# A change to a kernel

A Trainium2 kernel in raw Bass. Each change is traced through the code before it is run; then its result is given, and at the end why.

## The inputs

From the reference program:

~~~python
kernel_name = 'mk_flamingo_gated_d4_seqx_r8_a27d3c'
~~~

The reference program's inputs, by name, type and shape:

~~~text
x: float32 [32, 128, 128]
ctx_1024: float32 [32, 128, 128]
mask_BxSxS2_ff0: float32 [32, 128, 128]
mask_BxS2_ik0: int32 [32, 128]
g_xattn: float32 [4]
g_ffn: float32 [4]
L0_xattn_wq: float32 [128, 128]
L0_xattn_bq: float32 [128]
L0_xattn_wk: float32 [128, 128]
L0_xattn_bk: float32 [128]
L0_xattn_wv: float32 [128, 128]
L0_xattn_bv: float32 [128]
L0_xattn_wo: float32 [128, 128]
L0_xattn_bo: float32 [128]
L0_ffn_w1: float32 [512, 128]
L0_ffn_w2: float32 [128, 512]
L1_ffn_w_gate: float32 [512, 128]
L1_ffn_w_up: float32 [512, 128]
L1_ffn_w_down: float32 [128, 512]
L2_xattn_w_q: float32 [128, 128]
L2_xattn_w_kv: float32 [128, 16]
L2_xattn_w_concat: float32 [128, 128]
L2_ffn_switch_w: float32 [128, 8]
L2_ffn_switch_b: float32 [8]
L2_ffn_w1: float32 [8, 128, 512]
L2_ffn_b1: float32 [8, 512]
L2_ffn_w2: float32 [8, 512, 128]
L2_ffn_b2: float32 [8, 128]
L3_xattn_WQ: float32 [128, 128]
L3_xattn_WK: float32 [128, 128]
L3_xattn_WV: float32 [128, 128]
L3_xattn_WO: float32 [128, 128]
L3_ffn_W_exp: float32 [128, 512]
L3_ffn_b_exp: float32 [512]
L3_ffn_up_weights: float32 [9, 256, 2, 2]
L3_ffn_up_bias: float32 [512]
L3_ffn_down_weights: float32 [9, 256, 2, 2]
L3_ffn_W_con: float32 [512, 128]
L3_ffn_b_con: float32 [128]
L3_ffn_down_bias: float32 [128]
~~~

## The kernel

This version passes the check below. Parts that the changes do not touch are left out, as marked.

~~~python
from contextlib import ExitStack
import concourse.bass as bass
from concourse import mybir
ALU = mybir.AluOpType
ACT = mybir.ActivationFunctionType
AX = mybir.AxisListType
F32 = mybir.dt.float32
BF16 = mybir.dt.bfloat16
F16 = mybir.dt.float16
I32 = mybir.dt.int32
P = 128
NT = 32
# ... lines 13 to 17 left out
NQ = NT // QT
NP = NT // 2
HID = 512
NC = HID // P
NE = 8
# ... lines 23 to 29 left out
PART_ROWS = (NE + 1) * REGION
# ... lines 31 to 47 left out
LAST_PHASE = "F3"
ORDER = ["L0", "F0", "L1", "F1", "L2", "F2", "L3", "F3"]
def gated_layers(nc, A, out, q_scratch, v_scratch, o_scratch, slot_in, slot_out):
    phases = ORDER[:ORDER.index(LAST_PHASE) + 1]
    ctx = ExitStack()
    with ctx:
# ... lines 54 to 103 left out
        switch_w = sb("switch_w", [P, NE])
        switch_b = sb("switch_b", [P, NE])
# ... lines 106 to 126 left out
        con_nat = early[:, 0:HID].rearrange("p (n d) -> p n d", d=P)
        moe_w2 = sb("moe_w2", [P, NE, NC, P])
        con_bias = sb("con_bias", [P, 2, P])
# ... lines 130 to 132 left out
        up_row = sb("up_row", [1, HID])
        w_down = sb("w_down", [P, NC, P])
        quant_src = [bf_up[:, i // 2, i % 2, :] for i in range(4)] + [w_down[:, :, :].rearrange("p c d -> p (c d)")]
# ... lines 136 to 200 left out
        gate = sb("gate", [P, NT])
# ... lines 202 to 219 left out
        def shared_name(name):
            phase, _, signal = name.partition("_")
            if phase in ("a", "L1", "F3") and signal in ("xn", "xt", "xe"):
                return "tile_" + signal, {"a": 0, "L1": NQ, "F3": NQ + NT}[phase]
# ... lines 224 to 229 left out
            if name in ("a_qp", "F3_hp"):
                return "tile_proj", (phase == "F3") * 2 * NQ
            if phase in ("F0", "F1"):
                return "bit_" + signal, (phase == "F1" and signal != "hm") * NT
            return name, 0
        def S(name):
            name = shared_name(name)[0]
            if name not in s:
                s[name] = sem(name)
            return s[name]
# ... lines 240 to 246 left out
        def live(u, n=NT):
            return not isinstance(u, int) or 0 <= u < n
        def each_tile(eng, body, lead=1, tail=1, n=NT, loop_from=LOOP_FROM):
            for t in range(-lead, loop_from):
                body(t, t % 2)
            loop_to = n - max(2, 2 * ((lead + 1) // 2))
            with eng.Fori(loop_from, loop_to - 1, 2) as i:
                body(i, 0)
                body(i + 1, 1)
            for t in range(loop_to, n + tail):
                body(t, t % 2)
        def tile_of(buf, t):
            return buf[:, bass.ds(t * P, P)]
        def column(buf, t):
# ... lines 261 to 267 stand in the diff
        NORMS = {"F0": 0, "L1": NT, "F1": 2 * NT, "L2": 3 * NT, "L3": 4 * NT, "F3": 5 * NT}
        SIZES_FROM, SCALES_IN, QUANTISED_FROM = 9, 15, 17
        CON_AT, DOWN_FROM = 9, 12
        TENSOR_BETWEEN = {12: range(-X_LEAD, -5), 13: (-5,), 14: (-4, -3)}
        SCALAR_BETWEEN = {11: range(-X_LEAD, -6), 12: (-6, -5), 13: (-4, -3)}
        R_XT, R_HOT, R_RANK, R_ROW = 7, 10, 11, 12
        ROUTE_BEFORE = {-2: NT + 2, 5: NT + 3, 6: NT + 4, 7: NT + 5, 8: NT + 6, 9: NT + 7, 11: NT + 8}
        SECOND_TABLE_FROM, TRANSPOSED_AT, MASKS_FROM = 12, 13, 16
        RETURN_FROM = 30
        LAST_HEAD = {NS - 10: range(-X_LEAD, -6), NS - 6: (-6,), NS - 5: (-5,), NS - 4: (-4,), NS - 3: (-3,)}
        def first_of(quad_no):
            return quad_no % (NQ // PARTS) == 0
        def slots_before(part, i):
            return (part * NS_PART - i + OUT_RING - 1) // OUT_RING
# ... lines 282 to 285 left out
        def iterations(layer):
            return range(-1 - PROJECT if layer == "L0" else -X_LEAD, NT + (R_ROW - QT + 1 if layer == "L2" else ATT[layer]["lag"]))
        def quad_done(t, after):
            return (t - after) // QT if (t - after) % QT == 0 and 0 <= (t - after) // QT < NQ else None
# ... lines 290 to 294 left out
        def xt_bank(layer, u):
            return bank[5 if layer == "F0" and u < 3 else 6]
        def rows_in(slot):
            way, n = slot % WAYS, slot // WAYS
            return (f"q_out_slot_in{way}" if way < 2 else f"st_v_slot_in{way - 2}"), 16 * (NQ // 2 + n)
        def weights_in(slot):
            way, n = slot % WAYS, slot // WAYS
            return ((f"L0_oo_slot_w{way}", 16 * (NT // 2 + n)) if way < 2 else
                    (f"L0_v_slot_w{way - 2}", 16 * (NQ // 2 + n)))
        def rows_out(slot):
            return f"G_back{slot % OUT_RING}", 16 * (slot // OUT_RING)
        def bit_pairs(layer):
            return NP if layer == "F1" else 0
# ... lines 308 to 312 left out
        def _(sp):
            tok = "b s d -> s b d"
            def layer0_weight(i, name):
                sp.dma_start(l0_nat[:, i, :], A[name]).then_inc(S("w_l0"), 16)
            def chunk_load(c):
                first, last = CHUNKS[c]
                b, columns = slice(QT * first, QT * last), slice(QT * first * P, QT * last * P)
                sp.dma_start(x[:, columns].rearrange("p (b d) -> p b d", d=P),
                             A["x"][b].rearrange(tok)).then_inc(S(f"chunk_in{c}"), 16)
                if c == 0:
                    layer0_weight(2, "L0_xattn_wv")
                    layer0_weight(1, "L0_xattn_wk")
                    layer0_weight(3, "L0_xattn_wo")
                sp.dma_start(context[:, columns].rearrange("p (b d) -> p b d", d=P),
                             A["ctx_1024"][b].rearrange(tok)).then_inc(S(f"ctx_in_o_back{c}"), 16)
            layer0_weight(0, "L0_xattn_wq")
            for c in range(4):
# ... lines 330 to 345 stand in the diff
                                 A["L2_xattn_w_kv"][:, i * DH:(i + 1) * DH].unsqueeze(1).broadcast_to([P, NH, DH])
                                 ).then_inc(S("w_att"), 16)
                sp.dma_start(l2_wo[:, :], A["L2_xattn_w_concat"]).then_inc(S("w_att"), 16)
                sp.dma_start(l3_wq[:, :], A["L3_xattn_WQ"]).then_inc(S("w_att"), 16)
                sp.dma_start(l3_wkv[:, 0, :], A["L3_xattn_WK"]).then_inc(S("w_att"), 16)
                sp.dma_start(l3_wkv[:, 1, :], A["L3_xattn_WV"]).then_inc(S("w_att"), 16)
# ... lines 352 to 362 stand in the diff
                    u = t - 2
                    if live(u):
                        wait(sp, "t_on", u + 1)
                        sp.dma_start(o_scratch[u].rearrange("h i d -> i h d"),
                                     o_tok[:, u % 2, :].rearrange("i (h d) -> i h d", d=DH)
                                     ).then_inc(S(f"L0_oo_slot_w{u % 2}"), 16)
                    u = t - 3
                    if live(u):
                        wait(sp, f"L0_oo_slot_w{u % 2}", 16 * (u // 2 + 1))
                        past(sp, "t_ot", u - 3)
                        sp.dma_start(o_back[:, u % 4, :], o_scratch[u].rearrange("h (r c) d -> (h r) (c d)", r=8)
                                     ).then_inc(S(f"ctx_in_o_back{u % 4}"), 16)
                    c = quad(t, 8)
# ... lines 376 to 379 left out
                    if c is not None:
                        past(sp, "t_xt", c - 1)
                        sp.wait_ge(S(f"q_out_slot_in{c % 2}"), 16 * (c // 2 + 1))
# ... lines 383 to 386 left out
                    if c is not None:
                        past(sp, "t_pv", 2 * (QT * c - QT))
                        sp.wait_ge(S(f"st_v_slot_in{c % 2}"), 16 * (c // 2 + 1))
                        sp.dma_start(vals[:, c % 2 * QT:c % 2 * QT + QT, :, 0:DH].rearrange("k j h d -> k (j h) d"),
                                     v_scratch[QT * c:QT * c + QT].rearrange("u h i d -> i (u h) d")
                                     ).then_inc(S(f"L0_v_slot_w{c % 2}"), 16)
                    c = t + PROJECT
                    if live(c, NQ):
                        rows = slice(QT * c, QT * c + QT)
                        for n, (scratch, stage, name) in enumerate(((q_scratch, stage_q, "q_out_slot_in"),
                                                                    (v_scratch, stage_v, "st_v_slot_in"))):
                            sp.wait_ge(S("a_qv"), 2 * c + n + 1)
                            past(sp, f"{name}{c % 2}", 16 * (c // 2))
# ... lines 400 to 408 stand in the diff
            sp.wait_ge(S("wq_ready"), 5)
            sp.dma_start(bf_up[:, 0, 0, :], A["L3_ffn_W_exp"]).then_inc(S("w_f3"), 16)
# ... lines 411 to 416 stand in the diff
                for first, last, of in ((0, NE, slice(0, NE)), (NE, NE + 1, slice(NE - 1, NE))):
                    table = expert_w[first:last]
                    sp.dma_start(table[:, :, 0:HID], A["L2_ffn_w1"][of]).then_inc(S("w_table"), 16)
                    sp.dma_start(table[:, :, HID + NC:HID + BW],
                                 A["L2_ffn_b2"][of].unsqueeze(1).broadcast_to([last - first, P, P])
                                 ).then_inc(S("w_table"), 16)
                    for e in range(first, last):
                        sp.dma_start(expert_w[e, :, HID:HID + NC],
                                     A["L2_ffn_b1"][min(e, NE - 1)].rearrange("(c p) -> p c", p=P),
                                     allow_slow_non_contiguous=True).then_inc(S("w_table"), 16)
                sp.wait_ge(S("zero_set"), 1)
                n = ROWS // P // NE
                for i in range(NE):
                    sp.dma_start(expert_rows[i * n * P:(i + 1) * n * P, :].rearrange("(r p) d -> p r d", p=P),
                                 over_blocks(zeros[:, :], n)).then_inc(S("zeroed"), 16)
            if "L2" in phases:
                sp.wait_ge(S("L1_pv"), NT)
            if "F2" in phases:
# ... lines 435 to 445 left out
                for s_no in range(NS):
# ... lines 447 to 457 left out
                    row = sp.value_load(row_int[0:1, s_no:s_no + 1], min_val=part * PART_ROWS,
                                        max_val=(part + 1) * PART_ROWS - P)
                    sp.dma_start(slot_x[:, s_no % RING, :], expert_rows[bass.ds(row, P), :]
# ... lines 461 to 464 left out
                    sp.dma_start(weight_ring[:, s_no % WEIGHT_RING, :],
                                 expert_w[bass.ds(row // REGION - part * (NE + 1), 1)].rearrange("e d f -> (e d) f")
                                 ).then_inc(S(name), 16)
                returned_rows(1)
            done = {"L0": "L0_res", "F0": "F0_res", "L1": "L1_res", "F1": "F1_res", "L2": "L2_res",
                    "F2": "B_res", "L3": "L3_res", "F3": "F3_res"}[LAST_PHASE]
            before = 0
            if LAST_PHASE in ("L0", "L2", "L3"):
                done, before = "t_res", NT * ATT[LAST_PHASE]["number"]
# ... lines 474 to 482 left out
        def _(pool):
# ... lines 484 to 548 left out
            pool.wait_ge(S("a_xn"), NQ)
# ... lines 550 to 552 left out
            def butterfly_weights(n):
                src = A["L3_ffn_down_weights"][STAGES - 1 - n] if n < STAGES else A["L3_ffn_up_weights"][n - STAGES]
                pool.dma_start(bf_w[:, n % 2, :],
                               src.rearrange("k i j -> (k i j)").unsqueeze(0).broadcast_to([P, 1024])
                               ).then_inc(S(f"bf_in{n % 2}"), 16)
            def butterfly_step(k):
# ... lines 559 to 575 left out
                if i < 4:
                    c = i if up else (0, 2, 1, 3)[i]
                    weight = wv[:, c].unsqueeze(1).broadcast_to([P, 2, HID // 2 // w_n, w_n]) if up else wv[:, c]
# ... lines 579 to 597 left out
                pool.tensor_copy(rows[:, :, 1, :], left).then_inc(S("t_na"), 1)
                pool.wait_ge(S("t_na"), done + 3)
                pool.tensor_tensor(rows[:, :, 2, :], left, rows[:, :, 1, :], ALU.subtract).then_inc(S("t_na"), 1)
            n_butterfly = 0
            def butterfly_steps(n, last_stage):
                nonlocal n_butterfly
                for _ in range(n):
                    if n_butterfly < 6 * last_stage:
                        butterfly_step(n_butterfly)
                        n_butterfly += 1
            def down_begins():
                for i in range(2):
                    pool.wait_ge(S(f"q_out_slot_in{i}"), 16 * NQ // 2)
# ... lines 611 to 617 stand in the diff
                butterfly_weights(STAGES)
                butterfly_weights(STAGES + 1)
            def beside_last_attention():
                for v in range(NT):
                    split_maxima(2 * NT, v)
                    if v == 7:
                        norms(6 * NT, 16, 24, keep_scale=True)
                    elif v == 12:
                        norms(6 * NT, 24, NT, keep_scale=True)
                    elif v == 18:
                        norms(7 * NT, 0, 8)
                    elif v > 10:
                        butterfly_steps(3, 2 * STAGES)
                norms(7 * NT, 8, 24)
                norms(7 * NT, 24, NT)
            def quantised_weight(i, operation):
                own, inverse = quant_src[i], quant_inv[:, i:i + 1]
                if i == 0:
                    pool.wait_ge(S("wscale"), 1)
                if operation == 0:
                    link(pool.tensor_scalar(own, own, inverse, MAGIC, ALU.mult, ALU.add))
                elif operation == 1:
                    link(pool.tensor_scalar(own, own, -MAGIC, 1.0, ALU.add, ALU.mult))
# ... lines 641 to 648 stand in the diff
                    pool.wait_ge(S("con_T"), 1)
                if v >= DOWN_FROM:
                    butterfly_steps(3, STAGES)
                if 0 <= v - QUANTISED_FROM < 15:
                    quantised_weight(*divmod(v - QUANTISED_FROM, 3))
            for first, last in ((0, 8), (8, 24), (24, NT)):
                norms(NT, first, last)
            def rounded_F1(stats_before):
                pairs, steps = bit_pairs("F1"), NP + 2
                for j in range(-4, NP):
                    u, v = j + 4, j + 2
                    inv = small[:, j % 2, 8:12]
                    if live(u, NP) or live(v, NP):
                        pool.wait_ge(S("bit_inv"), steps + j + 5)
                    if live(u, NP):
# ... lines 664 to 669 left out
                    if j >= 3 and j % 4 == 3 and j < NP - 1:
# ... lines 671 to 685 left out
            if "F2" in phases:
# ... lines 687 to 693 left out
                def rows_of_quad(c):
                    pool.wait_ge(S("R_cnt"), c + 1)
                    first = starts_0[:, c // (NQ // PARTS), :] if first_of(c) else starts[:, QT, :]
# ... lines 697 to 701 left out
                    if first_of(c + 1):
                        link(pool.tensor_copy(ends[:, c // (NQ // PARTS), :], starts[:, QT, :]))
# ... lines 704 to 716 left out
                for c in range(NQ):
                    norm_of_quad(c)
                    if 1 <= c < NQ - 1:
                        rows_of_quad(c - 1)
                        scatter(c - 1)
                for s_no in range(NS):
# ... lines 723 to 728 left out
                    if s_no == 3:
                        rows_of_quad(NQ - 2)
                    elif s_no == 5:
                        scatter(NQ - 2)
                    elif s_no == 7:
                        rows_of_quad(NQ - 1)
                    elif s_no == 9:
                        scatter(NQ - 1)
# ... lines 737 to 753 left out
        def _(act):
            def row(name):
                return A[name].unsqueeze(0).broadcast_to([P, A[name].shape[0]])
            act.dma_start(gates[:, 0:4], row("g_xattn")).then_inc(S("gates_in"), 16)
            act.dma_start(gates[:, 4:8], row("g_ffn")).then_inc(S("gates_in"), 16)
            act.dma_start(bq_row[:, :], row("L0_xattn_bq")).then_inc(S("bias_in"), 16)
            act.dma_start(bv_row[:, :], row("L0_xattn_bv")).then_inc(S("bias_in"), 16)
            act.dma_start(bo_row[:, :], row("L0_xattn_bo")).then_inc(S("bias_in"), 16)
            act.dma_start(bk_row[:, :], row("L0_xattn_bk")).then_inc(S("bias_in"), 16)
            act.wait_ge(S("gates_in"), 32)
            act.activation(tgate[:, :], gates[:, :], ACT.Tanh).then_inc(S("tgate"), 1)
            def project(c):
                n = c + 1
                if live(n, NQ):
# ... lines 768 to 774 left out
                if live(c, NQ):
# ... lines 776 to 778 left out
                    if c < NQ // 2:
                        act.activation(contextT[:, QT * P * c:QT * P * (c + 1)], bank[2 + c % 2], ACT.Copy
                                       ).then_inc(S("a_ctxT"), 1)
            def attention(layer):
                number, own, lag = ATT[layer]["number"], layer != "L0", ATT[layer]["lag"]
                tiles, quads = number * NT, number * NQ
                own_quads = quads - NQ
                if not own:
                    act.wait_ge(S("one_head"), 1)
                def quad_bank(c):
                    return bank[2] if layer == "L2" and c == 0 else bank[5]
# ... lines 790 to 808 left out
                def iteration(t):
# ... lines 810 to 840 left out
                    u, w = t - lag, t - R_XT
                    if layer == "L2" and live(w):
# ... lines 843 to 847 left out
                    if layer == "L2" and live(w):
# ... lines 849 to 878 left out
            def bit_ffn(layer, gated, steps, next_iteration=None):
                pairs = bit_pairs(layer)
                for j in steps:
                    u = j + 3
                    if live(u, NP):
                        for r in range(2):
                            act.wait_ge(S("bit_hp"), 2 * (pairs + u) + r + 1)
                            if gated:
                                past(act, "bit_hm", 2 * (u - 1) + r + 1)
                                g = act.activation(bit_gate[:, r, :], bank[2 * r], ACT.Silu,
                                                   scale=small[:, u % 2, 12 + r:13 + r])
                            else:
                                past(act, "bit_ht", pairs + u - 1)
                                g = act.activation(bit_hid[:, 2 * (u % 2) + r, :], bank[2 * (u % 2) + r], ACT.Gelu,
                                                   scale=small[:, u % 2, 12 + r:13 + r])
                            g.then_inc(S("bit_ge"), 1)
                    u = j + 5
                    if live(u, NP):
                        past(act, "bit_qx", pairs + u - 1)
                        act.wait_ge(S("norms"), NORMS[layer] + 2 * u + 2)
                        for n in (2 * u, 2 * u + 1):
                            m = act.activation(xn_quad[:, n % 4, :], tile_of(x, n), ACT.Identity,
                                               bias=shift[:, n:n + 1], scale=rstd[:, n:n + 1])
                        m.then_inc(S("bit_xn"), 1)
                    u = j + 4
                    if live(u, NP):
                        act.wait_ge(S("bit_xt"), pairs + u + 1)
                        past(act, "bit_hp", 2 * (pairs + u - 1))
                        act.activation(xqT_bf[:, u % 2, :], xt_bank(layer, u).bitcast(F16)[:, 0:2 * P], ACT.Copy,
                                       bias=-HALF_ZERO).then_inc(S("bit_xe"), 1)
                    v = j + 2
                    if live(v, NP):
                        act.wait_ge(S("bit_ht"), pairs + v + 1)
                        past(act, "bit_yp", pairs + v - 1)
                        act.activation(bit_hidT[:, v % 2, :], bank[4 + v % 2].bitcast(F16)[:, 0:2 * HID], ACT.Copy,
                                       bias=-HALF_ZERO).then_inc(S("bit_he"), 1)
                    if next_iteration is not None and j in SCALAR_BETWEEN:
                        if j == min(SCALAR_BETWEEN):
                            act.wait_ge(S("bit_qx"), 2 * NP)
                        for t in SCALAR_BETWEEN[j]:
                            next_iteration(t)
# ... lines 920 to 927 stand in the diff
                        wait(act, "L1_xt", t + 4)
                        wait(act, "L1_sp", t + 2)
                        act.activation(xnT[:, 1 - p, :], bank[1 - p][:, 0:P], ACT.Copy).then_inc(S("L1_xe"), 1)
                    if live(t + 1):
                        wait(act, "L1_nm", t + 2)
                        wait(act, "L1_tp", t)
                        wait(act, "L1_r", 2 * t)
                        act.activation(hid2[:, 1 - p, 0:P], hid[:, 1 - p, 0:P], ACT.Exp,
                                       bias=small[:, 1 - p, 0:1],
                                       accum_out=small[:, 1 - p, 1:2]).then_inc(S("L1_ex"), 1)
                    if live(t):
                        wait(act, "L1_tp", t + 1)
                        wait(act, "L1_pv", t - 1)
                        act.activation(oT[:, p, :], bank[4 + p][:, 0:P], ACT.Copy).then_inc(S("L1_te"), 1)
                each_tile(act, l1, lead=3)
            if "F1" in phases:
                iteration = attention("L2")
                bit_ffn("F1", True, range(-5, NP), iteration)
            if "L2" in phases:
                for t in range(-2, NT + 2):
                    iteration(t)
            if "F2" in phases:
                last_iteration = attention("L3")
                def routing_weights(part):
                    at = slice(part * NT_PART, (part + 1) * NT_PART)
                    act.wait_ge(S("R_hot"), (part + 1) * NQ // PARTS)
# ... lines 954 to 974 left out
            if "L3" in phases:
# ... lines 976 to 979 left out
            if "F3" in phases:
# ... lines 981 to 996 left out
        def _(pe):
# ... lines 998 to 1005 left out
            def project(c):
                n = c + 1
                if live(n, NQ):
# ... lines 1009 to 1017 left out
                if live(c, NQ):
# ... lines 1019 to 1027 left out
                        m = pe.matmul(bank[7][:, j * P:(j + 1) * P], tile_of(contextT, QT * c + j),
                                      l0_T[:, 2, :], start=True, stop=True)
                    m.then_inc(S("a_qp"), 1)
                if c == 0:
                    for j in range(QT):
                        m = pe.matmul(bank[6][:, j * P:(j + 1) * P], tile_of(contextT, j), l0_T[:, 1, :],
                                      start=True, stop=True)
                    m.then_inc(S("t_kp"), 1)
            def attention(layer):
                number, own = ATT[layer]["number"], layer != "L0"
                lag, masked = ATT[layer]["lag"], layer == "L3"
                tiles, quads = number * NT, number * NQ
                own_tiles, own_quads = tiles - NT, quads - NQ
                pe.wait_ge(S("pool_set"), SET_VALS)
                pe.wait_ge(S("fut"), 5)
                if own:
                    pe.wait_ge(S("w_att"), 16 * 8)
                def quad_bank(c):
                    return bank[2] if layer == "L2" and c == 0 else bank[5]
                wq, wk, wv, wo = {
                    "L0": (None, l0_T[:, 1, :], None, l0_T[:, 3, :]),
                    "L2": (l2_wq[:, :], l2_wkv[:, 0, :], l2_wkv[:, 1, :], l2_wo[:, :]),
                    "L3": (l3_wq[:, :], l3_wkv[:, 0, :], l3_wkv[:, 1, :], l3_wo[:, :])}[layer]
                def group(buf, u, g):
                    at = slice(u % QT * P, u % QT * P + P)
                    rows = slice(HR * g, HR * g + HR)
                    return buf[rows, u // QT % 2, at] if len(buf.shape) == 3 else buf[rows, u // QT % 2, :, at]
                def pair_of_scores(u, g, v, f):
                    if live(u):
                        pe.wait_ge(S("t_q23"), 2 * (quads + u // QT + 1))
                        pe.wait_ge(S("t_q01"), 2 * (quads + u // QT + 1))
                        past(pe, "t_ex", 2 * (tiles + u) + g)
                    if live(v):
# ... lines 1061 to 1115 left out
                def iteration(t):
                    u, w = t - lag, t - R_XT
                    routed = layer == "L2" and live(w)
                    if layer == "L2" and t == -6:
                        pe.wait_ge(S("bit_ge"), 2 * 2 * NP)
                    if layer == "L2" and t == -3:
                        pe.wait_ge(S("bit_hm"), 2 * NP)
                    if layer == "L2" and t == 0:
# ... lines 1124 to 1128 left out
                    if not own and t == -2:
                        pe.wait_ge(S("a_qv"), 2 * NQ)
# ... lines 1131 to 1135 left out
                    if layer == "L2":
# ... lines 1137 to 1142 left out
                            pe.wait_ge(S(f"ctx_in_o_back{u % 4}"), 16 * (u // 4 + 2))
                        past(pe, "t_oe", tiles + u)
                        pe.transpose(bank[7][:, 0:P], o_tok[:, u % 2, :] if own else o_back[:, u % 4, :], ident[:, :]
                                     ).then_inc(S("t_ot"), 1)
                    if routed:
                        pe.wait_ge(S("R_xn"), w + 1)
                        past(pe, "t_oe", done(u))
                        pe.transpose(bank[7][:, 2 * P:3 * P], ring[:, w % ROUTE_RING, 0:P], ident[:, :]).then_inc(S("R_xt"), 1)
                    if live(t + 1):
                        pe.wait_ge(S("t_na"), 4 * (tiles + t + 2))
                        past(pe, "t_nm", tiles + t + 1)
                        past(pe, "t_on", done(t - 1))
                        past(pe, "t_res", done(u))
# ... lines 1156 to 1162 stand in the diff
                        m.then_inc(S("wT"), 1)
                    if not own and t == CON_AT + 1:
                        pe.wait_ge(S("con_T"), 1)
                    c = quad(t, 6)
                    if c is not None:
                        if own:
                            pe.wait_ge(S("t_xn"), own_tiles + QT * (c + 1))
                            past(pe, "t_ve", own_quads + c)
                        else:
                            pe.wait_ge(S(f"L0_q{c % 2}"), 16 * (c // 2 + 1))
                        past(pe, "t_kn", quads + c)
                        for j in range(QT):
                            m = pe.transpose(quad_bank(c)[:, j * P:(j + 1) * P],
# ... lines 1176 to 1197 left out
                        pe.wait_ge(S("t_oe"), tiles + u + 1)
# ... lines 1199 to 1210 left out
                    if routed:
                        pe.wait_ge(S("R_xe"), w + 1)
                        past(pe, "t_oe", done(u + 1))
                        pe.matmul(bank[7][:, P:P + NE], xnT[:, w % 2, :], switch_w[:, :], start=True, stop=True
                                  ).then_inc(S("R_lp"), 1)
                    c = quad_done(t, R_RANK)
                    if layer == "L2" and c is not None:
# ... lines 1218 to 1227 left out
                    if own and c is not None:
# ... lines 1229 to 1233 left out
                        if layer == "L2" and c == 0:
# ... lines 1235 to 1238 left out
            def quantised_weights(layer, gated):
                for i in (0, 1, 2):
                    if i == 1 and not gated:
                        continue
                    n = {("F0", 0): 1, ("F0", 2): 2, ("F1", 0): 3, ("F1", 1): 4, ("F1", 2): 5}[layer, i]
# ... lines 1244 to 1250 left out
            def bit_ffn(layer, gated, steps, next_iteration=None):
                pairs = bit_pairs(layer)
                for j in steps:
                    u = j + 3
                    if live(u, NP):
# ... lines 1256 to 1267 left out
                    if live(v, NP):
# ... lines 1269 to 1277 left out
                    if live(u, NP):
# ... lines 1279 to 1285 left out
                    if live(v, NP):
                        pe.wait_ge(S("bit_hq"), pairs + v + 1)
                        past(pe, "bit_he", pairs + v - 1)
                        for r in range(2):
                            for c in range(NC):
                                at = r * HID + c * P
                                m = pe.transpose(bank[4 + v % 2].bitcast(F16)[:, at:at + P],
                                                 low_halves(bit_hid[:, 2 * (v % 2) + r, c * P:(c + 1) * P]),
                                                 ident_half[:, :])
                        m.then_inc(S("bit_ht"), 1)
                    if next_iteration is not None and j in TENSOR_BETWEEN:
                        for t in TENSOR_BETWEEN[j]:
                            next_iteration(t)
# ... lines 1299 to 1309 stand in the diff
                        wait(pe, "L1_xn", t + 4)
                        wait(pe, "L1_xe", t + 2)
                        pe.transpose(bank[1 - p][:, 0:P], xn[:, 1 - p, :], ident[:, :]).then_inc(S("L1_xt"), 1)
                    if live(t + 2):
                        wait(pe, "L1_xe", t + 3)
                        wait(pe, "L1_sm", t + 1)
                        pe.matmul(bank[2 + p][:, 0:P], xnT[:, p, :], tile_of(contextT, t + 2), start=True,
                                  stop=True).then_inc(S("L1_sp"), 1)
                    if live(t):
                        wait(pe, "L1_ex", t + 1)
                        wait(pe, "L1_te", t - 1)
                        pe.transpose(bank[4 + p][:, 0:P], hid2[:, p, 0:P], ident[:, :]).then_inc(S("L1_tp"), 1)
                    if live(t - 1):
                        wait(pe, "L1_te", t)
                        wait(pe, "L1_res", t - 2)
                        pe.matmul(bank[7 - p][:, 0:P], oT[:, 1 - p, :], tile_of(context, t - 1), start=True,
                                  stop=True).then_inc(S("L1_pv"), 1)
                each_tile(pe, l1, lead=3)
            if "F1" in phases:
                pe.wait_ge(S("L1_res"), NT)
                quantised_weights("F1", True)
                iteration = attention("L2")
                bit_ffn("F1", True, range(-4, NP), iteration)
            if "L2" in phases:
                for t in range(-2, NT + 2):
                    iteration(t)
            if "F2" in phases:
                last_iteration = attention("L3")
                pe.wait_ge(S("t_ve"), NQ)
                pe.wait_ge(S("w_moe"), 16 * 2)
                w2 = moe_w2[:, :, :, :].rearrange("f e c d -> f (e c d)")
                expert = {}
                def load_expert(t):
                    if t == NS_PART:
                        pe.wait_ge(S("R_slots"), 2)
                    if 0 <= t < NS:
                        expert[t] = pe.value_load(expert_int[0:1, t:t + 1], min_val=0, max_val=NE - 1)
                def last_weights():
                    pe.wait_ge(S("mask_f"), 1)
                    pe.wait_ge(S("R_cnt"), NQ)
                    for i in range(1 + HG):
                        m = pe.transpose(bank[7][:, i * NT:(i + 1) * NT], mask_f[:, i * P:(i + 1) * P],
                                         ident[0:NT, 0:NT])
                    m.then_inc(S("wT"), 1)
                pe.wait_ge(S("w_exp"), 16)
                pe.wait_ge(S("R_slots"), 1)
# ... lines 1356 to 1395 left out
            if "L3" in phases:
                for t in range(-2, iterations("L3").stop):
                    last_iteration(t)
            if "F3" in phases:
# ... lines 1400 to 1406 left out
                pe.wait_ge(S("up_row"), 1)
                for c in range(NC):
                    m = pe.matmul(bank[1][:, c:c + 1], up_row[0:1, c * P:(c + 1) * P], ones[0:1, 0:1],
# ... lines 1410 to 1435 left out
        def _(dve):
# ... lines 1437 to 1479 left out
            def project(c):
# ... lines 1481 to 1483 left out
                if live(c, NQ):
                    if c >= NQ // 2:
# ... lines 1486 to 1499 left out
            def attention(layer):
                number, own = ATT[layer]["number"], layer != "L0"
                lag, gate = ATT[layer]["lag"], ATT[layer]["gate"]
                tiles, quads = number * NT, number * NQ
# ... lines 1504 to 1517 left out
                def iteration(t):
                    u, v, w = t - lag, t + 2, t - R_XT
# ... lines 1520 to 1534 left out
                    if live(t + 1):
                        dve.wait_ge(S("t_mt"), tiles + t + 2)
                        past(dve, "t_s2", 2 * (tiles + t))
                        dve.tensor_tensor(nmax_one[:, (t + 1) % 2, :, :], over_blocks(bank[6][:, 3 * P:4 * P].bitcast(BF16)[:, 0:P], HG),
                                          max_row[:, :].unsqueeze(2).broadcast_to([P, HG, P]), ALU.mult
# ... lines 1540 to 1568 left out
                    if live(t - 1):
# ... lines 1570 to 1574 left out
                        dve.tensor_tensor(o_tok[:, (t - 1) % 2, :].rearrange("q (h d) -> q h d", d=DH), sums[:, :, 0:DH],
                                          o_inv[:, :].unsqueeze(2).broadcast_to([P, NH, DH]), ALU.mult
# ... lines 1577 to 1580 left out
                    if live(u):
# ... lines 1582 to 1584 left out
                        dve.scalar_tensor_tensor(out=tile_of(x, u), in0=bank[6][:, 2 * P:3 * P],
                                                 scalar=tgate[:, gate:gate + 1], in1=tile_of(x, u),
                                                 op0=ALU.mult, op1=ALU.add).then_inc(S("t_res"), 1)
                    c = quad_done(t, R_RANK) if layer == "L2" else None
# ... lines 1589 to 1593 left out
                    if layer == "L2" and live(w):
                        dve.wait_ge(S("R_lp"), w + 1)
                        dve.tensor_tensor(logits[:, w // QT % 2, w % QT, :], bank[7][:, P:P + NE], switch_b[:, :], ALU.add
# ... lines 1597 to 1601 left out
                    if layer == "L2" and c is not None:
                        hot_experts(c)
                    if layer == "L2" and t == NT + 2:
                        mask_rows()
                    c = quad_done(t, R_ROW)
                    if layer == "L2" and c is not None:
# ... lines 1608 to 1613 left out
                    if not own and 0 <= i < 5:
                        dve.wait_ge(S("w_quant"), 16 * 5)
                        link(dve.tensor_reduce(quant_sum[:, i:i + 1], quant_src[i], AX.X, ALU.add,
# ... lines 1617 to 1620 left out
            def mask_rows():
# ... lines 1622 to 1624 left out
                dve.tensor_copy(mask_f[:, P:(1 + HG) * P].rearrange("t (b n j) -> t b n j", b=HG, j=HR),
                                mask_f[:, 0:P].rearrange("t (b j) -> t b j", j=HR).unsqueeze(2)
                                .broadcast_to([NT, HG, HG, HR])).then_inc(S("mask_f"), 1)
            def hot_experts(c):
                own, of_quad = logits[:, c % 2, :, :], off_max[:, QT * c:QT * c + QT, :]
                most = quad_m.unsqueeze(2).broadcast_to([P, QT, NE])
# ... lines 1631 to 1639 left out
            def quantised_weights(gated, gate):
# ... lines 1641 to 1645 left out
                for col, i in enumerate((first, first, down, down, other)):
                    if i == down:
                        link(dve.tensor_scalar(ffn_sw[:, col:col + 1], quant_scale[:, i:i + 1], tgate[:, gate:gate + 1],
# ... lines 1649 to 1651 left out
            def bit_ffn(layer, gated, steps):
                pairs = bit_pairs(layer)
                for j in steps:
                    u, v = j + 4, j + 2
                    a, b = live(u, NP), live(v, NP)
# ... lines 1657 to 1662 left out
                    if live(j, NP):
# ... lines 1664 to 1682 left out
                    if live(j, NP):
# ... lines 1684 to 1689 left out
                    if live(j, NP):
# ... lines 1691 to 1706 left out
                            m = dve.tensor_scalar(xq[:, n, :], xn_quad[:, n, :], inv[:, r:r + 1], TO_HALF, ALU.mult,
                                                  ALU.add)
                        m.then_inc(S("bit_qx"), 1)
                    if b:
                        for r in range(2):
                            n = 2 * (v % 2) + r
                            m = dve.tensor_scalar(bit_hid[:, n, :], bit_hid[:, n, :], inv[:, 2 + r:3 + r], TO_HALF,
                                                  ALU.mult, ALU.add)
                        m.then_inc(S("bit_hq"), 1)
            def first_steps(t):
                if "F0" in phases:
                    if t == NT:
                        quantised_weights(False, 4)
# ... lines 1720 to 1727 stand in the diff
            if "L1" in phases:
                def l1(t, p):
                    if live(t + 2):
                        wait(dve, "L1_sp", t + 3)
                        wait(dve, "L1_ex", t + 1)
                        dve.scalar_tensor_tensor(out=hid[:, p, 0:P], in0=bank[2 + p][:, 0:P], scalar=L1_SCALE,
                                                 in1=tile_of(add_mask, t + 2), op0=ALU.mult,
                                                 op1=ALU.add).then_inc(S("L1_sm"), 1)
                    if live(t):
                        wait(dve, "L1_ex", t + 1)
                        dve.reciprocal(small[:, p, 2:3], small[:, p, 1:2]).then_inc(S("L1_r"), 1)
                    if live(t + 2):
                        wait(dve, "L1_sm", t + 3)
# ... lines 1741 to 1757 left out
            if "F1" in phases:
                quantised_weights(True, 5)
                bit_ffn("F1", True, range(-4, NP))
            def slot_table(part, step):
                of_part = slice(part * NS_PART, (part + 1) * NS_PART)
                local = slot_no[0:1, 0:NS_PART]
                if step == 0:
                    dve.wait_ge(S("R_start"), (part + 1) * NQ // PARTS)
# ... lines 1766 to 1780 left out
                elif step == 2:
                    link(dve.tensor_tensor(slot_of, local.unsqueeze(2).broadcast_to([1, NS_PART, NE - 1]),
# ... lines 1783 to 1791 left out
            if "L2" in phases:
                iteration = attention("L2")
                for t in range(iterations("L2").start, NT + 2):
# ... lines 1795 to 1797 left out
            if "F2" in phases:
                def gates_of(part):
# ... lines 1800 to 1803 left out
                    link(dve.tensor_scalar(gate[:, at], route_m[:, 1, at], tgate[:, 6:7], None, ALU.mult))
                    dve.sem_inc(S("R_gate"), 1)
                def last_masks(step):
# ... lines 1807 to 1823 left out
                    else:
                        first, last = KEEP_FROM[step - 3:step - 1]
                        n = last - first
                        link(dve.tensor_tensor(keep_home[step - 3][:, 0:n], ident_blocks[:, :].unsqueeze(1).unsqueeze(1)
                                               .broadcast_to([P, n, HG, HR]),
                                               keep_all[:, 1:1 + HG, first:last].rearrange("p b t -> p t b").unsqueeze(3)
# ... lines 1830 to 1832 left out
                def add_returned(first, last):
                    part = first // NT_PART
                    for t in range(first, last):
# ... lines 1836 to 1838 left out
                        dve.scalar_tensor_tensor(out=x[:, t * P:(t + 1) * P], in0=returned[part][:, at:at + P],
                                                 scalar=gate[:, t:t + 1], in1=x[:, t * P:(t + 1) * P],
# ... lines 1841 to 1868 left out
            if "L3" in phases:
# ... lines 1870 to 1878 left out
            if "F3" in phases:
                dve.wait_ge(S("bf_step"), 12 * STAGES)
                link(dve.tensor_tensor(up_row[:, :], up_row[:, :], bf_up[0:1, STAGES % 2, 1, :], ALU.add))
                dve.sem_inc(S("up_row"), 1)
                link(dve.tensor_tensor(con_bias[:, 0, :], con_bias[:, 0, :], con_bias[:, 1, :], ALU.add))
                link(dve.tensor_scalar(con_bias[:, 0, :], con_bias[:, 0, :], tgate[:, 7:8], None, ALU.mult))
# ... lines 1885 to 1889 left out
                def f3(t, p):
# ... lines 1891 to 1895 left out
                    if live(t):
                        dve.tensor_tensor(tile_of(x, t), tile_of(x, t), con_bias[:, 0, :],
# ... lines 1898 to 1921 left out
~~~

## The check

Each version is built for the chip and then run in the instruction-level simulator with its race detector on. The run must end, and the outputs must be finite and agree with the reference within bounds. A version can fail by a data race, a semaphore race, a deadlock, NaN or inf, wrong values, a read of memory that it has not written, or a refusal by the build. The simulator fills memory that was never written with NaN and refuses most reads of bytes that still belong to an earlier tile. The race detector takes semaphore waits and drains, with what follows from them, as order. Queue order serves between TensorE's matmuls and transposes, except in the row-tile case below; on another engine it does not order a compute instruction's write after an earlier compute instruction's read, whatever the distance. It also counts as data races, when nothing orders them, two engines on one PSUM bank and 32-partition quadrant, reads included; two matmuls from different row tiles of one tiling mode into one bank and quadrant; and two Pool instructions in which different Q7 cores both read or both write the same 16 partitions, the cores being counted from each operand's start partition. A wait on an engine's compute instruction covers its earlier compute instructions. Most reads of SBUF or PSUM bytes last written under another tensor's name are refused, padding included.

## Change 1, to the kernel above

~~~diff
--- before.py
+++ after.py
@@ -261,7 +261,7 @@
             return buf[:, bass.ds(t, 1)]
         def over_blocks(ap, n):
             return ap.unsqueeze(1).broadcast_to([ap.shape[0], n, ap.shape[1]])
-        ATT = {"L0": dict(number=0, gate=0, lag=4), "L2": dict(number=1, gate=2, lag=2),
+        ATT = {"L0": dict(number=0, gate=0, lag=5), "L2": dict(number=1, gate=2, lag=2),
                "L3": dict(number=2, gate=3, lag=2)}
         SPLIT_BY_POOL = ("L0", "L3")
         X_LEAD = 10
@@ -330,16 +330,7 @@
                 chunk_load(c)
             def row(name):
                 return A[name].unsqueeze(0).broadcast_to([P, A[name].shape[0]])
-            def quantised_layers_weight(i):
-                name = ("L0_ffn_w1", "L0_ffn_w2", "L1_ffn_w_gate", "L1_ffn_w_up", "L1_ffn_w_down")[i]
-                if i in (1, 4):
-                    sp.dma_start(quant_src[i], A[name]).then_inc(S("w_quant"), 16)
-                else:
-                    sp.dma_start(quant_src[i].rearrange("p (c d) -> p c d", d=P),
-                                 A[name].rearrange("(c p) d -> p c d", p=P)).then_inc(S("w_quant"), 16)
             def later_weights():
-                for n in range(2):
-                    sp.wait_ge(S(f"q_out_slot_in{n}"), 16 * NQ // 2)
                 sp.dma_start(l2_wq[:, :], A["L2_xattn_w_q"]).then_inc(S("w_att"), 16)
                 for i in range(2):
                     sp.dma_start(l2_wkv[:, i, :].rearrange("p (h d) -> p h d", d=DH),
@@ -352,11 +343,9 @@
                 sp.dma_start(l3_wo[:, :], A["L3_xattn_WO"]).then_inc(S("w_att"), 16)
                 sp.dma_start(switch_w[:, :], A["L2_ffn_switch_w"]).then_inc(S("w_moe"), 16)
                 sp.dma_start(switch_b[:, :], row("L2_ffn_switch_b")).then_inc(S("w_moe"), 16)
-                sp.dma_start(con_bias[:, 0, :], row("L3_ffn_b_con")).then_inc(S("w_con"), 16)
-                sp.dma_start(con_bias[:, 1, :], row("L3_ffn_down_bias")).then_inc(S("w_con"), 16)
-                sp.dma_start(up_row[:, :], A["L3_ffn_up_bias"].unsqueeze(0)).then_inc(S("w_con"), 16)
-                sp.dma_start(con_nat[:, :, :], A["L3_ffn_W_con"].rearrange("(c p) d -> p c d", p=P)
-                             ).then_inc(S("w_con"), 16)
+                sp.dma_start(con_bias[:, 0, :], row("L3_ffn_b_con")).then_inc(S("w_f3"), 16)
+                sp.dma_start(con_bias[:, 1, :], row("L3_ffn_down_bias")).then_inc(S("w_f3"), 16)
+                sp.dma_start(up_row[:, :], A["L3_ffn_up_bias"].unsqueeze(0)).then_inc(S("w_f3"), 16)
                 sp.dma_start(mask_nat[:, :], A["mask_BxS2_ik0"]).then_inc(S("keep_in"), 16)
             def l0_rows():
                 for t in iterations("L0"):
@@ -400,9 +389,8 @@
                             sp.dma_start(scratch[rows].rearrange("u h (r c) d -> (h r) u (c d)", r=8),
                                          stage[:, rows, :]).then_inc(S(f"{name}{c % 2}"), 16)
                     if t == 1:
-                        later_weights()
-                    if 3 <= t < 8:
-                        quantised_layers_weight(t - 3)
+                        sp.dma_start(con_nat[:, :, :], A["L3_ffn_W_con"].rearrange("(c p) d -> p c d", p=P)
+                                     ).then_inc(S("w_con"), 16)
             sp.wait_ge(S("pool_set"), SET_VALS)
             l0_rows()
             sp.wait_ge(S("t_s1"), 2 * NT)
@@ -411,6 +399,7 @@
             sp.dma_start(bf_up[:, 0, 1, :], row("L3_ffn_b_exp")).then_inc(S("w_f3"), 16)
             sp.dma_start(add_mask[:, :].rearrange("p (b d) -> p b d", d=P),
                          A["mask_BxSxS2_ff0"].rearrange(tok)).then_inc(S("mask_in"), 16)
+            later_weights()
             sp.dma_start(moe_w2[:, :, :, :].rearrange("p e c d -> p (e c) d"),
                          A["L2_ffn_w2"].rearrange("e (c p) d -> p (e c) d", p=P)).then_inc(S("w_exp"), 16)
             if "F2" in phases:
@@ -611,7 +600,7 @@
                 butterfly_weights(0)
                 butterfly_weights(1)
             def up_begins():
-                pool.wait_ge(S("w_f3"), 16 * 2)
+                pool.wait_ge(S("w_f3"), 16 * 5)
                 pool.wait_ge(S("R_slots"), PARTS)
                 for c in range(4):
                     pool.wait_ge(S(f"scattered_{c}"), 16 * QT * PARTS)
@@ -641,8 +630,17 @@
                 else:
                     pool.tensor_scalar(quant_bf0[:, i, :] if i < 2 else quant_bf[:, i - 2, :], own, 1.0, -1.0,
                                        ALU.min, ALU.max).then_inc(S("wq_ready"), 1)
+            def quantised_layers_weight(i):
+                name = ("L0_ffn_w1", "L0_ffn_w2", "L1_ffn_w_gate", "L1_ffn_w_up", "L1_ffn_w_down")[i]
+                if i in (1, 4):
+                    pool.dma_start(quant_src[i], A[name]).then_inc(S("w_quant"), 16)
+                else:
+                    pool.dma_start(quant_src[i].rearrange("p (c d) -> p c d", d=P),
+                                 A[name].rearrange("(c p) d -> p c d", p=P)).then_inc(S("w_quant"), 16)
             for v in range(NT):
                 split_maxima(0, v)
+                if 1 <= v < 6:
+                    quantised_layers_weight(v - 1)
                 if v == DOWN_FROM - 4:
                     down_begins()
                 if v == DOWN_FROM:
@@ -920,8 +918,8 @@
             iteration = attention("L0")
             for t in iterations("L0"):
                 iteration(t)
-                if "F0" in phases and t > NT - 1:
-                    bit_ffn("F0", False, range(t - NT - 5, t - NT - 4) if t < NT + 3 else range(-2, NP))
+                if "F0" in phases and t > NT:
+                    bit_ffn("F0", False, range(t - NT - 6, t - NT - 5) if t < NT + 4 else range(-2, NP))
             if "L1" in phases:
                 def l1(t, p):
                     if live(t + 3):
@@ -1156,7 +1154,7 @@
                         pe.transpose(bank[6][:, 3 * P:4 * P].bitcast(BF16)[:, 0:P], nmax_parts[:, (t + 1) % 2, :],
                                      ident_bf[:, :]).then_inc(S("t_mt"), 1)
                     if not own and t == CON_AT:
-                        pe.wait_ge(S("w_con"), 64)
+                        pe.wait_ge(S("w_con"), 16)
                         pe.wait_ge(S("t_kn"), quads + (t + 4) // QT + 1)
                         for i in range(NC):
                             m = pe.transpose(bank[5][:, i * P:(i + 1) * P], con_nat[:, i, :], ident[:, :])
@@ -1299,11 +1297,11 @@
             iteration = attention("L0")
             for t in iterations("L0"):
                 iteration(t)
-                if "F0" in phases and t == NT:
+                if "F0" in phases and t == NT + 1:
                     pe.wait_ge(S("t_mx"), 2 * NT)
                     quantised_weights("F0", False)
-                if "F0" in phases and t > NT - 1:
-                    bit_ffn("F0", False, range(t - NT - 4, t - NT - 3) if t < NT + 3 else range(-1, NP))
+                if "F0" in phases and t > NT:
+                    bit_ffn("F0", False, range(t - NT - 5, t - NT - 4) if t < NT + 4 else range(-1, NP))
             if "L1" in phases:
                 def l1(t, p):
                     if live(t + 3):
@@ -1720,8 +1718,8 @@
                     bit_ffn("F0", False, range(t - NT - 4, t - NT - 3))
             iteration = attention("L0")
             for t in iterations("L0"):
-                if t > NT:
-                    first_steps(t - 1)
+                if t > NT + 1:
+                    first_steps(t - 2)
                 iteration(t)
             if "F0" in phases:
                 bit_ffn("F0", False, range(-1, NP))
~~~

### Trace

1. Hunks in order.
- `ATT["L0"]["lag"]` goes 4 to 5. `iterations("L0")` ends at NT+4 = 36 instead of 35, and `u = t - lag` shifts for `o_back`, the `t_ot`/`t_oe` stages, bank 7, bank 6 and `t_res`.
- SP loses `quantised_layers_weight`, and `later_weights` loses its two waits on `q_out_slot_in{n}`.
- `con_bias` (two loads) and `up_row` move from `w_con` to `w_f3`. `con_nat` leaves `later_weights`.
- At SP `t == 1` only `con_nat` is loaded (`w_con` +16). `later_weights()` now follows the `add_mask` load.
- `up_begins` waits `w_f3` for 80 instead of 32.
- Pool issues the five `quant_src` loads at v = 1..5.
- ACT, PE and DVE start the interleaved F0 steps one iteration later. The PE `w_con` wait goes 64 to 16.

2. `o_back` ring under lag 5. SP fills `o_back[:, u % 4, :]` with u = t-3 after `past(sp, "t_ot", u - 3)`. For u = 4 this asks for t_ot >= 1, so tile 0 has been transposed and slot 0 is free. For u = 31 it asks for 28, which covers tile 27 in slot 3. PE transposes tile u at t = u+5 after `ctx_in_o_back{u%4} >= 16*(u//4+2)`. For u = 0 that is 32: 16 from the chunk load plus 16 from this one. For u = 31 it is 144 = 16 + 8*16. Can tile u+4 raise the same semaphore while PE still waits for tile u? SP needs t_ot >= u+1 before that load, so the wait has been met. The ring of four is safe from overwriting whatever the lag.

3. Does the ring deadlock? SP at t asks for the transpose of tile t-7, which PE does at t-2. PE at t asks for the load of tile t-5, which SP issues at t-2. SP also waits `t_on` for tile t-2, which DVE produces at t-1. None points at its own future. `o_tok` and `L0_oo_slot_w` stay at u = t-2 and t-3 on SP, so they do not move.

4. Tail of F0. ACT before: t = 32, 33, 34 give j = -5, -4, -3, and t = 35 gives range(-2, 16). After: t = 33 gives range(-5,-4), t = 34 gives -4, t = 35 gives -3, and t = 36 gives range(-2, NP). No step is lost or doubled. PE after: t = 33, 34, 35 give -4, -3, -2, and t = 36 gives range(-1, NP), with `quantised_weights` at t = 33 before j = -4. DVE: t > 33 calls `first_steps(t - 2)`, so t = 34, 35, 36 give first_steps(32), (33), (34), that is the weights and j = -4, -3, -2, then range(-1, NP). All three engines cover their ranges once.

5. PSUM in that tail. At PE t = 33 u is 28; before, at t = 32, u was also 28. The F0 step therefore meets the same output tiles as before, while scores and t-1 work are one iteration further on. `xt_bank` keeps pairs 0 to 2 of F0 on bank 5. Bank 6 and bank 7 gates such as `past(pe, "t_res", done(u))` and `past(pe, "t_oe", tiles + u)` are written in u and follow the lag. The body of `done` is left out. No new pairing of engines on a bank appears in the printed lines.

6. `con_nat = early[:, 0:HID]` is loaded at t = 1 without the old q_out wait. Could `early` hold the q staging buffer, still read by the store of quad 7? The definition of `early` is left out. The removed wait needed all q stores issued by t = 1, so PROJECT is at least 6 and the last store may be just ahead. The Trainium skill's DMA page says that DMAs through one engine are not ordered, so queue position would not help. What is ordered: each store does `past(sp, f"{name}{c % 2}", 16 * (c // 2))`. At c = 2 that asks for 16, so quad 0 has landed; at c = 6 it asks for 48 on slot 0 and at c = 7 for 48 on slot 1, so quads 0 to 5 have landed. Only quads 6 and 7 can be in flight. `con_nat` is 512 columns, the size of one quad of 128-column tiles, at the front of `early`. If `early` starts with the q staging, these are quad 0's bytes, already stored. If it holds `l0_nat`, the waits on `a_qv` come after projections that need those weights transposed. Both likely layouts close; a different layout stays unseen.

7. `w_con` has a single load, and PE waits 16 at CON_AT = 9. A full 16 means that the data landed. The wait of 64 would have hung and was changed. `con_bias` and `up_row` are read by DVE after `bf_step >= 12*STAGES`. Pool reaches the up steps only after `up_begins`, which waits `w_f3 >= 80`: two `bf_up` loads plus three. The order carries to DVE, and 80 is the full total, so no partial count is used there. Any other `w_f3` wait is left out.

8. `later_weights` after `wq_ready >= 5` on SP. Is there a cycle? `wq_ready` comes from Pool at v = 17..31 within L0. That needs `w_quant`, now issued by Pool itself, and `con_T`, fed by the `con_nat` load that SP issued earlier. PE waits `w_att` 128 in `attention("L2")`, and `w_moe` at F2, both after L0. The eight `w_att` loads remain: 1+2+1+1+1+1 = 7 with `l2_wkv` twice, plus `l3_wo`, giving 8. `keep_in` feeds a mask whose reader is left out; its role in L3 puts it late.

9. The dropped q_out waits for the moved loads: by the end of `l0_rows` SP has itself waited for every q store when loading quads 0 to 7, so those loads have the same guard or better.

10. Pool loads at v = 1..5. The DMAs are plain same-dtype copies to SBUF, legal on that queue. Five times 16 meets `dve.wait_ge(S("w_quant"), 16 * 5)`, with nothing else on that semaphore in print. Pool's `quantised_weight(0, 0)` at v = 17 waits `wscale`, which DVE raises after its reductions, so Pool's own reads are ordered after the loads. Could `bf_up` overlap a buffer still in use at v = 1? Its definition is left out. `w_down` is its own tensor from `sb("w_down", ...)`. The SP reload of `bf_up` comes after `wq_ready >= 5`, so the reload overwrites nothing early. The guard that SP's former loads inherited from q_out is gone, and Pool's `down_begins` waits q_out only at v = 8, which is a remaining possibility only if `bf_up` lies in staging bytes.

11. Weighing. Counts, the F0 schedule and the ring agree, and no certain fault is met. The riskiest new access is the `con_nat` write at t = 1, closed for the front quad by `past(sp, f"{name}{c % 2}", 16 * (c // 2))`. The residual risk is a data race through an unseen alias of `early` or `bf_up`. The forecast is a pass.

Verdict before the run: it passes the check (chance of passing: 66 in 100).

### Result

The version failed with a data race.

~~~text
RaceCondition: Single-core race (core 0)
READ(switch_w) without proper synchronization with prior op WRITE(switch_w) that updates w_moe to 16, but this READ only waited on w_moe >= 0. The prior op is SDMA packets on HWDGE queue of SP (qSPDynamicHW) engines 0,1,2,3,4,5,6,7,8,9,10,11,12,13,14,15 (#120 on engine 0).
Prior Instruction I-323 :  SP DMACopy out=[dt.float32@switch_w_set:[[8, 128], [1, 8]]] in=[dt.float32@in_L2_ffn_switch_w_dram_set:[[8, 128], [1, 8]]] queue=qSPDynamicHW mode=Copy oob_is_err=True cce_op=AluOpType.bypass single_packet=False ant_dge_precooked=True  update:S[w_moe]+=16
Current Instruction I-10878 :  PE Matmult wait:S[t_oe]>=38 out=[dt.float32@bank67_set+640:[[1024, 128], [1, 8]]] in=[dt.float32@switch_w_set:[[8, 128], [1, 8]], dt.float32@xnT_set:[[256, 128], [1, 128]]] start_tensor_calc=True stop_tensor_calc=True tile_size=(128, 128) tile_position=(0, 0)  update:S[R_lp]++1
~~~

## Trying a fix

The message pairs SP's load of `switch_w` (I-323, `w_moe` to 16) with PE's router matmul I-10878, which raises `R_lp`. The printed PE wait on `w_moe` stands under F2, after the L2 iterations. Before the change, PE's L0 wait for `w_con` at 64 ordered the load: four later loads on the same queue fed that count, and each engine's increment follows its earlier writes. Moving `later_weights()` behind `con_nat` and cutting the wait to 16 ended that cover. `w_att` at 128 counts only earlier loads. PE needs `w_moe` at 32 before L2 routing. Beside the `w_att` wait, this also covers `switch_b`, which DVE reads after `R_lp`; restoring the old `w_con` total would undo the regrouping.

~~~diff
--- before.py
+++ after.py
@@ -1041,4 +1041,5 @@
                 if own:
                     pe.wait_ge(S("w_att"), 16 * 8)
+                    pe.wait_ge(S("w_moe"), 16 * 2)
                 def quad_bank(c):
                     return bank[2] if layer == "L2" and c == 0 else bank[5]
~~~

The two printed `w_moe` loads make exactly 32, so the wait covers both switch tensors, and `R_lp` carries the order to DVE. SP issues them after `wq_ready` at 5 and the mask load, with no printed dependence on L1 or L2, so no cycle is expected. The remaining risk is a left-out reader of `con_bias`, `up_row` or `mask_nat` that also leaned on the old `w_con` count, or a hidden alias. Those seem less likely than a pass. Chance of passing: 82 in 100.

The patched version passed the check.

The pass bears out the missing order on `switch_w`, and the full count of 32 covers `switch_b` as well; the patched version was not run on a chip. This cures the fault and keeps the regrouping. The wait stands before F1's `bit_ffn`, so PE gives up starting F1 ahead of these two loads; just before the router matmul under `if routed:` would be the narrower place. In L3 and F2 the same count is already met.

## Why change 1 failed

The Trainium skill's DMA page says that each engine's increment is a strongly ordered write, landing after that engine's earlier writes. `con_nat` and `switch_w` each span 128 partitions and so use all 16 engines; that made the old full count at `CON_AT` a cover. A chip lacks the order too. L1 and F1 leave long slack, so a stale read there is unlikely; not run.

The trace in hindsight. Step 8 is where the fault was missed: its statement that PE waits "`w_moe` at F2, both after L0" is true of the failing version, but it asks only about a cycle. It did not look for a read of `switch_w` before F2. The `if routed:` block, with `routed = layer == "L2" and live(w)`, shows one a layer earlier.

Step 7 checked the new count of 16 but not what the old wait of 64 also covered. Step 9's "same guard or better" holds for the dropped `q_out_slot_in` guard, the only one it compares, and leaves out the `w_con` cover. Step 11's "no certain fault is met" is false, and so is its choice of the `con_nat` write as the riskiest new access.

Step 6's reason that queue position would not help is too broad: within one ring a later packet's write comes after an earlier packet's read, though nothing is ordered across engines. Step 6 closed on guessed layouts of `early`, and step 10 left a possible alias of `bf_up`. The patched version keeps both accesses, and its run reports neither. The recounts in steps 2, 7 and 8 hold: 144 for tile 31, five `w_f3` loads for 80, and eight `w_att` loads.

To carry over. When loads are reordered on a DMA queue or a wait's count is lowered, list every earlier load on the same queue and engines that the old wait covered, and find what still orders each before its first read, such as a full-count wait on the load itself, or on a later load on the same queue that uses the same engines.
